# A change to a kernel

A Trainium2 kernel in raw Bass. Each change is traced through the code before it is run; then its result is given, and at the end why.

## The inputs

From the reference program:

~~~python
kernel_name = 'mk_cond_resid_d4_seqx_r4_e3e60c'
~~~

The reference program's inputs, by name, type and shape:

~~~text
x: float32 [8, 256, 1024]
itok_B_0_4: int32 [8]
condB_codebook: float32 [8]
itok_B_0_2: int32 [8]
itok_B_0_7: int32 [8]
L0_cond_weight: float32 [1024, 1024]
L0_cond_lora_A: float32 [5, 1024, 32]
L0_cond_lora_B_w: float32 [1024, 32]
L1_cond_weight: float32 [1024, 1024]
L1_cond_scale_log: float32 [1024, 8, 1]
L1_cond_lora_A: float32 [64, 1024]
L1_cond_lora_B: float32 [1024, 64]
L2_cond_W: float32 [1024, 1024]
L2_cond_lora_A: float32 [5, 1024, 32]
L2_cond_lora_B_w: float32 [1024, 32]
L3_cond_W: float32 [1024, 1024]
L3_cond_Wr: float32 [8, 1024]
L3_cond_A: float32 [8, 16, 1024]
L3_cond_B: float32 [8, 1024, 16]
~~~

## The kernel

This version passes the check below. Parts that the changes do not touch are left out, as marked.

~~~python
from contextlib import ExitStack
from math import factorial
import concourse.bass as bass
from concourse import mybir
ALU = mybir.AluOpType
ACT = mybir.ActivationFunctionType
AX = mybir.AxisListType
F32 = mybir.dt.float32
F32R = mybir.dt.float32r
I32 = mybir.dt.int32
U32 = mybir.dt.uint32
P = 128
# ... lines 13 to 18 left out
BANK = 512
class Chain:
    def __init__(self, eng, sem):
        self.eng, self.sem, self.n = eng, sem, 0
# ... lines 23 to 26 left out
def build(nc, x, lab0, codebook, lab2, lab7, W0, A0, B0, W1, scale_log, A1, B1, W2, A2, B2, W3, Wr, A3, B3, out):
    BATCH, SEQ, D = x.shape
    LABELS, _, R = A0.shape
    R1 = A1.shape[0]
    E, RE, _ = A3.shape
    ER = E * RE
    KT = D // P
    G1 = scale_log.shape[1]
    LEVELS = codebook.shape[0]
# ... lines 36 to 38 left out
    C_ALL = C_LOW2 + LABELS * R
    NR = ER + E
    assert (D, PER_BATCH, D // G1, ER, KT, LEVELS, R1, R) == (1024, 2, P, P, 8, 8, 64, 32)
    C_A = D + R
    B2_PASS = KT - 1
# ... lines 44 to 49 stand in the diff
    STEPS = ("M1", "E1", "E2", "M2", "M4", "M6", "M5", "F11", "M7", "F21", "F22", "M3", "F12")
    LEFT = ("A12", "A11", "A21", "A22", "S3", "S2", "S1", "S4")
    LEFT_FIRST = ("A12", "A11", "A21", "A22", "S2", "S1", "S3", "S4")
    SUMS = ("S1", "S3", "S2", "S4")
    COPIES = ("M1", "M6", "M5", "M7")
    OUTS = ("C11", "C21", "C22", "C12")
    def count(b, names, name, ahead=0):
        return b * len(names) + (ahead * len(names) + names.index(name) + 1)
    def left_count(b, name, ahead=0):
        if isinstance(b, int) and b == 0 and not ahead:
            return LEFT_FIRST.index(name) + 1
# ... lines 61 to 64 left out
    def right_count(op, k):
        return RIGHT.index((op, k)) + 1
    def sum_count(op, k):
        return 2 * k + ("T1", "T2").index(op) + 1
# ... lines 69 to 87 left out
    def thirds(width):
        part = -(-width // 6) * 2 if width < C_ALL else BANK
# ... lines 90 to 92 left out
    def splits(t):
        return t + 1
    with ExitStack() as ctx:
        def sb(name, shape, dt=F32):
            return ctx.enter_context(nc.sbuf_tensor(name, shape, dt))
        def sem(name):
            return ctx.enter_context(nc.semaphore(name))
        ident = sb("ident", [P, P])
        book = sb("book", [P, LEVELS])
        steps = sb("steps", [P, LEVELS])
# ... lines 103 to 112 left out
        def place(name, at, shape, dt=F32):
            with ExitStack() as spot:
                if at:
                    spot.enter_context(nc.sbuf_tensor(f"{name}_at", [P, at // 4], F32))
                return spot.enter_context(nc.sbuf_tensor(name, shape, dt))
        T_LO = 42240
# ... lines 119 to 123 left out
        ldelta = [place("ldelta0", T_LO + 37120, [P, D]), place("ldelta1", 196608, [P, D])]
        g, g_lo = place("g", 84480, [P, KT, C_LOW2]), place("g_lo", 84480, [P, KT, C_LOW2], F32R)
        scale, rscale = place("scale", 200704, [P, KT, G1]), place("rscale", 200960, [P, KT, G1])
        exp_t, exp_n = place("exp_t", 201216, [P, 2, KT, G1]), place("exp_n", 201728, [P, KT, G1], I32)
        bs = place("bs", 203776, [P, KT, 2 * R], F32R)
        bp = place("bp", 206080, [2 * R, C_ALL])
        a_hi, a_lo = place("a_hi", 121600, [P, D], F32R), place("a_lo", 125696, [P, D], F32R)
        bst = place("bst", 129792, [P, D], F32R)
# ... lines 132 to 138 stand in the diff
        ct4, ct4_lo = place("ct4", 154368, [P, HALF, HD]), place("ct4_lo", 154368, [P, HALF, HD], F32R)
        C_HI = {"T2": place("ct2_hi", 25856, [P, HALF, HD], F32R), "T3": place("ct3_hi", 34048, [P, HALF, HD], F32R),
                "T1": place("ct1_hi", 0, [P, HALF, HD], F32R), "T4": place("ct4_hi", 8192, [P, HALF, HD], F32R),
                "B22": place("cb22_hi", T_LO, [P, HALF, HD], F32R)}
        ring_hi = place("ring_hi", 137984, [P, 4, HALF, P], F32R)
# ... lines 144 to 180 left out
        PART_OF = {"M1": 0, "M6": 1, "M5": 2, "M7": 3, "C11": 0, "C12": 1, "C22": 2, "C21": 3}
# ... lines 182 to 201 left out
        def row(n, rows=slice(0, P), width=D):
            return a_t[rows, n, 0:width]
# ... lines 204 to 207 left out
        acc = ctx.enter_context(nc.psum_tensor("acc", [P, 2, 3 * BANK], F32))
        aux = ctx.enter_context(nc.psum_tensor("aux", [P, 2 * BANK], F32))
        BANKS = {"X": acc[:, 0, 0:BANK], "E1": acc[:, 0, BANK:BANK + 2 * E_W], "Y": acc[:, 0, 2 * BANK:3 * BANK],
                 "W": acc[:, 1, 0:BANK], "Z": acc[:, 1, BANK:2 * BANK], "E2": acc[:, 1, 2 * BANK:2 * BANK + 2 * E_W]}
        E_BANK = (BANKS["E1"], BANKS["E2"])
# ... lines 213 to 220 left out
        AUX_MIX = aux[:, P:3 * P]
        AUX_GATED = (aux[:, BANK + 2 * P:BANK + 3 * P], aux[:, 3 * P:4 * P])
# ... lines 223 to 225 left out
        small_in, tables_in, a3_in, a2_in = sem("small_in"), sem("tables_in"), sem("a3_in"), sem("a2_in")
# ... lines 227 to 248 left out
        w_split = sem("w_split")
        b2_hd, b2_done = sem("b2_hd"), sem("b2_done")
        u_hd, u_sum, u_done = sem("u_hd"), sem("u_sum"), sem("u_done")
        a1_zero, a1_hd, a1_done = sem("a1_zero"), sem("a1_hd"), sem("a1_done")
        b1_t, b1_hd, b1_done = sem("b1_t"), sem("b1_hd"), sem("b1_done")
        tables = sem("tables")
        ld_done = sem("ld_done")
        ld_ready = sem("ld_ready")
# ... lines 257 to 263 stand in the diff
        bp_part = sem("bp_part")
        bp_added = sem("bp_added")
        vb_hd, vb_done, vb_zero = sem("vb_hd"), sem("vb_done"), sem("vb_zero")
        zeroed, eyed = sem("zeroed"), sem("eyed")
# ... lines 268 to 283 left out
        logits_seen, x_seen, room_seen = sem("logits_seen"), sem("x_seen"), sem("room_seen")
        r_done = sem("r_done")
        d_ready, e_ready = sem("d_ready"), sem("e_ready")
        hg_ready, g_tr, g_hd, g_split = sem("hg_ready"), sem("g_tr"), sem("g_hd"), sem("g_split")
# ... lines 288 to 293 stand in the diff
            return w.rearrange("(k p) i -> p k i", p=P)
        def table_count(stage, k):
            return KT * stage + k + 1
        def wait_used(eng, p, k):
# ... lines 298 to 301 left out
        def a_block(m, ks=slice(0, KT)):
            return a_t[:, ks, 0:D].rearrange("p k (a f) -> p k a f", a=QUARTERS)[:, :, :, bass.ds(m * Q, Q)]
        def quartered(w):
            return w.rearrange("p k (a q) -> p k a q", a=QUARTERS)
        FIRST, SECOND = slice(0, HALF), slice(HALF, KT)
        def c_raw(name, p):
            m, ks = {"A11": (p, FIRST), "S2": (p, FIRST), "A12": (p, SECOND), "S4": (p, SECOND),
                     "A21": (HALF + p, FIRST), "S3": (HALF + p, FIRST), "D22": (HALF + p, FIRST),
                     "A22": (HALF + p, SECOND), "S1": (HALF + p, SECOND)}[name]
            return a_block(m, ks)
        def c_left(name, p):
            slot = C_LEFT.index((name, p)) % 4
# ... lines 314 to 320 left out
        def w3_at(k):
            return acc[:, 1, 0:D] if k % 2 else aux[:, :]
# ... lines 323 to 326 left out
        def _(sp):
            def load_w2(t):
                if t >= 2:
                    sp.wait_ge(w_split, splits(t - 2))
                sp.dma_start(w_st[:, t % 2], slices(W2)[:, :, t * P:(t + 1) * P]).then_inc(w_in[t % 2], 16)
            def load_w1(n):
                sp.dma_start(row(n), W1[n * P:(n + 1) * P, :]).then_inc(w1_in[n], 16)
            for k in range(KT):
                sp.dma_start(g[:, :, k * P:(k + 1) * P], slices(W3)[:, :, k * P:(k + 1) * P]).then_inc(w3_in[k], 16)
                if k == 0:
                    sp.dma_start(w_st[:, 0, 0:2], slices(W2)[:, 0:2, 0:P]).then_inc(first_in, 16)
                if k == 1:
                    sp.dma_start(w_st[:, 0, 2:KT], slices(W2)[:, 2:KT, 0:P]).then_inc(w_in[0], 16)
                    sp.wait_ge(wr_clear, 1)
                    for a in range(QUARTERS):
                        sp.dma_start(wr_st[a * Q:a * Q + E],
                                     Wr.rearrange("e (k a q) -> a e k q", a=QUARTERS, q=Q)[a]).then_inc(wr_in, 16)
                if k == 3:
                    sp.dma_start(a3_st, A3.rearrange("e r d -> (e r) d")).then_inc(a3_in, 16)
                if k == 6:
                    sp.dma_start(row(3, slice(0, R1)), A1).then_inc(a1_in, 16)
            load_w2(1)
            sp.dma_start(b1_raw, B1.rearrange("(k p) r -> p k r", p=P)).then_inc(lora_in, 16)
            sp.dma_start(book[:], codebook.rearrange("(a c) -> a c", a=1).to_broadcast([P, LEVELS])).then_inc(tables_in, 16)
            sp.dma_start(scale[:], scale_log.rearrange("(k p) g a -> p k (g a)", p=P)).then_inc(tables_in, 16)
            load_w1(0)
            load_w1(1)
            sp.dma_start(b2_raw, B2.rearrange("(k p) r -> p k r", p=P)).then_inc(small_in, 16)
# ... lines 355 to 357 left out
            sp.dma_start(labi[0:1, 0:BATCH], lab0.rearrange("(a c) -> a c", a=1)).then_inc(small_in, 16)
            sp.dma_start(labi[0:1, BATCH:], lab2.rearrange("(a c) -> a c", a=1)).then_inc(small_in, 16)
            sp.dma_start(lab7i[:], lab7.rearrange("(a c) -> a c", a=1).to_broadcast([P, BATCH])).then_inc(small_in, 16)
            sp.wait_ge(a1_done, 1)
            load_w1(3)
            load_w2(4)
            sp.wait_ge(b2_done, 1)
            load_w1(4)
            load_w2(5)
            sp.wait_ge(b1_t, 1)
            load_w1(5)
            load_w2(6)
            sp.wait_ge(a3_t, 2)
# ... lines 371 to 383 stand in the diff
                    sp.dma_start(dst[a * Q:(a + 1) * Q].rearrange("r (c f) -> r c f", c=QUARTERS),
                                 x_rows[bass.ds(row, P), f0:f0 + D // QUARTERS].rearrange("(c r) f -> r c f", r=Q)
                                 ).then_inc(landed, 16)
            def store(b, name, c=slice(0, HD), after=0):
                rows, c0 = b * (2 * P) + (0, P)[name[1] == "2"], (0, HD)[name[2] == "2"]
                sp.wait_ge(out_ready, count(b, OUTS, name) + after)
                sp.dma_start(out_rows[bass.ds(rows, P), c0 + c.start:c0 + c.stop],
                             parts[PART_OF[name]][:, c]).then_inc(out_done[PART_OF[name]], 16)
            sp.wait_ge(c_step, nth(C_STEPS, "V1b"))
            for e in range(E):
                sp.dma_start(b3_raw[:, :, e], B3[e].rearrange("(k p) r -> p k r", p=P)).then_inc(b3_in, 16)
            load_x(0, x_first, x_first_in)
            sp.wait_ge(c_step, nth(C_STEPS, "M6", HALF - 1))
            load_x(P)
            for l in range(LABELS):
                for a in range(QUARTERS):
                    sp.dma_start(a0_raw[a * Q:(a + 1) * Q, :, l * R:(l + 1) * R],
                                 A0[l].rearrange("(a k q) r -> a q k r", a=QUARTERS, q=Q)[a]).then_inc(a0_in, 16)
            sp.wait_ge(x_tr, 4)
            load_x(2 * P)
            def pair_io(b, ahead):
                if ahead > 0:
                    sp.wait_ge(x_tr, b * 4 + 6)
                    load_x(b * (2 * P) + 3 * P)
                store(b, "C11")
                if ahead > 1:
                    sp.wait_ge(x_tr, b * 4 + 8)
# ... lines 411 to 418 left out
            with sp.Fori(0, BATCH - 2) as b:
# ... lines 420 to 422 left out
            for i in range(4):
                sp.wait_ge(out_done[i], 16 * (BATCH + (i == PART_OF["C12"])))
        @block.gpsimd
        def _(pool):
            def add_eye(tile, m):
                return pool.tensor_tensor(tile[:, m, :], tile[:, m, :], ident[:], ALU.add)
# ... lines 429 to 442 left out
            def eye_delta(n):
                pool.wait_ge(v_ready, n + 1)
                at = ldelta[n % 2][:, n * P:(n + 1) * P]
                pool.tensor_tensor(at, at, ident[:], ALU.add).then_inc(ld_eye, 1)
            def eye_w0(k):
                pool.wait_ge(w0_in[k], 32)
                at = w0_raw[:, k, k * P:(k + 1) * P]
                pool.tensor_tensor(at, at, ident[:], ALU.add).then_inc(w0_eye, 1)
# ... lines 451 to 455 left out
            eye_w2(1)
            for n in range(4):
                eye_w2(n + 2)
                eye_delta(n)
# ... lines 460 to 468 stand in the diff
            def select(c, label_, src, c0, ks):
                pool.tensor_copy(sel_raw[:, ks, c:c + R], src[:, ks, bass.ds(label_ * R + c0, R)]).then_inc(sel_ready, 1)
            def select_both(l0, l2, ks=slice(0, KT)):
                select(0, l0, a0_raw, 0, ks)
                select(R, l2, ce, NR, ks)
            def twice(ap, rows):
                return ap.unsqueeze(1).to_broadcast([rows, 2, ap.shape[-1]])
# ... lines 476 to 481 left out
            def left_sums(b):
                pool.wait_ge(l_split, count(b, LEFT, "A22"))
                pool.sem_inc(room_seen, 1)
                left_sum("S1", "A21", "A22", ALU.add)
# ... lines 486 to 494 left out
            for p in range(HALF):
                pool.wait_ge(c_split, nth(C_LEFT, "A22", p))
                c_left_sum("S1", "A21", "A22", p, ALU.add)
# ... lines 498 to 508 left out
            pool.wait_ge(a0_in, 16 * LABELS * QUARTERS)
# ... lines 510 to 534 left out
        def _(act):
            act.sem_inc(acc_free, 2)
            def w_high(t, src, dst=None):
                dst = w_hi[:, t % 2] if dst is None else dst
                act.copy(dst, src).then_inc(w_hi_done, 1)
            def w2_high(t):
                act.wait_ge(w_eye, t + 1)
                w_high(t, w_st[:, t % 2])
# ... lines 543 to 569 left out
            act.mul(bst[0:R1], aux[0:R1, :], 0.5).then_inc(b1_hd, 1)
            act.wait_ge(small_in, 64)
            act.mul(bs[:, :, 0:R], b2_raw, 0.5).then_inc(b2_hd, 1)
            def copy_delta(n):
                act.wait_ge(ld_done, n + 1)
# ... lines 575 to 580 stand in the diff
                for gr in range(G1):
                    at = a_t[:, n, gr * P:(gr + 1) * P]
                    act.activation(at, at, ACT.Copy, scale=rscale[:, n, gr:gr + 1]).then_inc(n_ready, 1)
            def evacuate(dst, slot, row0, rows, width):
                parts = thirds(width)
                part = parts[0][1]
                banks = acc[row0:row0 + rows, slot, :].rearrange("p (n c) -> p n c", n=3)
                even = 3 if width == 3 * part else 2
                last = act.copy(dst[:, 0:even * part].rearrange("p (n c) -> p n c", n=even), banks[:, 0:even, 0:part])
                if even == 2:
                    last.then_inc(acc_part, 1)
                    last = act.copy(dst[:, 2 * part:width], banks[:, 2, 0:width - 2 * part])
                last.then_inc(acc_free, 1)
            def w2_step(t):
# ... lines 595 to 603 stand in the diff
                evacuate(g[:, m, :], p % 2, 0, P, C_LOW2)
            def out_a(n):
                p = pass_of(KT + n)
                act.wait_ge(acc_done, p + 1)
                evacuate(a_t[:, n, :], p % 2, 0, P, C_A)
            def w0_high(k):
# ... lines 610 to 665 stand in the diff
                if at >= 4:
                    before, q_ = C_LEFT[at - 4]
                    act.wait_ge(c_step, nth(C_STEPS, C_LAST_USE[before], q_))
                if name[0] != "A":
                    act.wait_ge(c_sum, nth(C_SUMS, name, p))
                act.copy(quartered(c_left(name, p)[0]), c_raw(name, p)).then_inc(c_hd, 1)
            def next_left_high(at):
                c_left_high(*C_LEFT[at])
            def table_high(kind, k):
                end = 2048 * (k + 1) if kind == "m" else 16384 + 4 * C_W * (k + 1)
                wait_used(act, 2 * KT, min(KT - 1, (end - 1) // (4 * C_LOW2)))
                dst, src_ = {"m": (m_hi[:, k], c_block(("B11", "B21")[k // HALF], k % HALF)),
                             "g": (x_hi[:, k, 0:NR], g[:, k, D:C_LOW2]),
                             "a": (x_hi[:, k, NR:], a2_raw[:, k, :])}[kind]
                act.copy(dst, src_).then_inc(table_hd, 1)
            def c_copy(dst, n, name, p, after, cols=slice(0, HD)):
# ... lines 682 to 696 left out
            act.wait_ge(a2_in, 16 * LABELS)
# ... lines 698 to 705 left out
            for p in range(HALF):
                c_copy(c12[:, p], C_X[p], "M1", p, "M1")
                next_left_high(4 * p + 4)
                if p == 0:
                    act.wait_ge(table_split, len(C_TABLES))
                    act.mul(ub[:, :, 0:R], a_t[:, :, D:C_A], 0.5).then_inc(u_hd, 1)
                    act.mul(ub[:, FIRST, 2 * R:3 * R], a_t[:, FIRST, D:C_A], -0.5).then_inc(u_hd, 1)
                    act.wait_ge(u_sum, 1)
                    act.mul(ub[:, SECOND, 2 * R:3 * R], a_t[:, SECOND, D:C_A], 0.5).then_inc(u_hd, 1)
# ... lines 715 to 733 left out
            def left_high(b, name, ahead=0):
                if name[0] == "A":
                    act.wait_ge(x_tr, b * 4 + (ahead * 4 + ("A11", "A12", "A21", "A22").index(name) + 1))
# ... lines 737 to 762 left out
            def others_high(ks):
                act.copy(e_all[:, ks, EH:E_W], ce[:, ks, 0:NR]).then_inc(e_hd, 1)
            def sel_high(ks=slice(0, KT)):
                act.copy(e_all[:, ks, 0:EH], sel_raw[:, ks, :]).then_inc(e_hd, 1)
# ... lines 767 to 777 left out
            for half in range(2):
                act.copy(b3_hi[half][:], aux[:, half * HD:(half + 1) * HD]).then_inc(b3_hd, 1)
            act.wait_ge(c_added, nth(C_ADDED, "V2"))
            for half in range(2):
                act.copy(c_hi[half * 2 * R:half * 2 * R + R, :], bp[0:R, C_LOW2:C_ALL]).then_inc(vb_hd, 1)
# ... lines 783 to 924 left out
        def _(dve):
            link = Chain(dve, dve_chain)
            def w_low(t, src, count, dst=None, high=None):
                dst, high = (w_lo[:, t % 2], w_hi[:, t % 2]) if dst is None else (dst, high)
                dve.wait_ge(w_hi_done, count)
                dve.tensor_tensor(dst, src, high.bitcast(F32), ALU.subtract).then_inc(w_split, 1)
# ... lines 931 to 936 left out
            for k in range(KT):
# ... lines 938 to 944 left out
                if k == 1:
                    w_low(0, w_st[:, 0, 2:KT], 1, w_lo[:, 0, 2:KT], w_hi[:, 0, 2:KT])
                    dve.wait_ge(wr_in, 16 * QUARTERS)
                    dve.transpose(wr_tr[:].rearrange("p k q -> p (k q)").bitcast(U32),
                                  wr_st[:].rearrange("p k q -> p (k q)").bitcast(U32)).then_inc(wr_t, 1)
# ... lines 950 to 964 left out
            dve.scalar_tensor_tensor(out=bst[R1:2 * R1], in0=aux[0:R1, :], scalar=0.5,
                                     in1=bst[0:R1].bitcast(F32), op0=ALU.mult, op1=ALU.subtract).then_inc(b1_done, 1)
# ... lines 967 to 976 left out
            def th(j):
                return thr[:, j:j + 1]
            link(dve.tensor_tensor(th(1), th(1), th(3), ALU.min))
            link(dve.tensor_tensor(th(5), th(5), th(3), ALU.max))
            link(dve.tensor_tensor(th(0), th(0), th(1), ALU.min))
            link(dve.tensor_tensor(th(6), th(6), th(5), ALU.max))
            link(dve.tensor_scalar(th(2), th(2), th(1), th(3), ALU.max, ALU.min))
            link(dve.tensor_scalar(th(4), th(4), th(3), th(5), ALU.max, ALU.min))
            xs, n_f, r_, p_ = scale[:], rscale[:], exp_t[:, 0], exp_t[:, 1]
            link(dve.tensor_scalar(xs, xs, EXP_LOW, EXP_HIGH, ALU.max, ALU.min))
            link(dve.tensor_scalar(n_f, xs, LOG2E, ROUND, ALU.mult, ALU.add))
            link(dve.tensor_scalar(n_f, n_f, ROUND, None, ALU.subtract))
            link(dve.scalar_tensor_tensor(out=r_, in0=n_f, scalar=-LN2_HIGH, in1=xs, op0=ALU.mult, op1=ALU.add))
            link(dve.scalar_tensor_tensor(out=r_, in0=n_f, scalar=-LN2_LOW, in1=r_, op0=ALU.mult, op1=ALU.add))
            link(dve.tensor_scalar(p_, r_, 1.0 / factorial(EXP_TERMS), None, ALU.mult))
            for d in range(EXP_TERMS - 1, 0, -1):
                link(dve.scalar_tensor_tensor(out=p_, in0=p_, scalar=1.0 / factorial(d), in1=r_,
                                              op0=ALU.add, op1=ALU.mult))
            link(dve.tensor_scalar(p_, p_, 1.0, None, ALU.add))
            link(dve.tensor_scalar(n_f, n_f, 127.0, float(1 << 23), ALU.add, ALU.mult))
            link(dve.tensor_copy(exp_n[:], n_f))
            link(dve.tensor_tensor(xs, p_, exp_n[:].bitcast(F32), ALU.mult))
            dve.reciprocal(rscale[:], xs).then_inc(tables, 1)
            def labels():
# ... lines 1001 to 1003 left out
                link(dve.tensor_scalar(labf[:, nb:], labf[:, 0:nb], 0.0, float(LABELS), ALU.is_lt, ALU.mult))
                link(dve.tensor_tensor(labf[:, 0:nb], labf[:, 0:nb], labf[:, nb:], ALU.add))
                link(dve.tensor_scalar(labf[:, 0:nb], labf[:, 0:nb], 0.0, LABELS - 1.0, ALU.max, ALU.min))
# ... lines 1007 to 1010 left out
                for b in range(BATCH):
                    last = dve.tensor_scalar(bias7[:, b, :], iota_f[:], lab7f[:, b:b + 1], 5.0, ALU.is_equal, ALU.mult)
                link(last)
            def split_b2():
# ... lines 1015 to 1034 stand in the diff
                dve.tensor_tensor(row(x), row(x), ldelta[x % 2][:], ALU.add).then_inc(v_ready, 1)
            def add_bp(rows, slot, psum_rows, width):
                for bank, (c0, c1) in enumerate(thirds(width)):
                    last = dve.tensor_tensor(bp[rows, c0:c1], acc[psum_rows, slot, bank * BANK:bank * BANK + c1 - c0],
                                             bp[rows, c0:c1], ALU.add)
                    if bank < 2:
# ... lines 1041 to 1107 stand in the diff
            def c_left_low(at):
                name, p = C_LEFT[at]
                hi, lo = c_left(name, p)
                dve.wait_ge(c_hd, at + 1)
                dve.tensor_tensor(quartered(lo), c_raw(name, p), quartered(hi).bitcast(F32), ALU.subtract).then_inc(c_split, 1)
            def table_low(kind, k):
                dve.wait_ge(table_hd, C_TABLES.index((kind, k)) + 1)
                dst, src_, high = {"m": (m_lo[:, k], c_block(("B11", "B21")[k // HALF], k % HALF), m_hi[:, k]),
                                   "g": (x_lo[:, k, 0:NR], g[:, k, D:C_LOW2], x_hi[:, k, 0:NR]),
                                   "a": (x_lo[:, k, NR:], a2_raw[:, k, :], x_hi[:, k, NR:])}[kind]
# ... lines 1118 to 1129 left out
            def low_rank_low(ks, c, scalar, n):
                dve.wait_ge(u_hd, n)
                dve.scalar_tensor_tensor(out=ub[:, ks, c + R:c + 2 * R], in0=a_t[:, ks, D:C_A], scalar=scalar,
                                         in1=ub[:, ks, c:c + R].bitcast(F32), op0=ALU.mult,
                                         op1=ALU.subtract).then_inc(u_done, 1)
            def c_add(name, p, dst, n, step, other):
                dve.wait_ge(c_step, nth(C_STEPS, step, p))
                dve.wait_ge(c_copied, nth(C_COPIED, other, p))
                src_ = {"M1": c12, "U2": c12, "U3": c21}[other][:, p]
                add_or_take(dst[:, p], c_bank(n), src_, ALU.add, c_added)
            def add_low_rank(name):
                dve.wait_ge(c_copied, nth(C_COPIED, name))
                c0, c1 = C_V_COLS[name]
                add_or_take(bp[0:R, c0:c1], c_bank(C_V[name])[0:R, 0:c1 - c0], bp[0:R, c0:c1], ALU.add, c_added)
# ... lines 1144 to 1176 left out
            def turn_block(h, src_):
                for half in range(2):
                    ks = slice(half * HALF, (half + 1) * HALF)
# ... lines 1180 to 1182 left out
            def x_turn(b, h, ahead=0):
                dve.wait_ge(x_in, b * (32 * QUARTERS) + 16 * QUARTERS * (2 * ahead + h))
# ... lines 1185 to 1231 left out
            for n in range(8):
# ... lines 1233 to 1235 left out
                if n == 5:
                    dve.wait_ge(x_first_in, 16 * QUARTERS)
# ... lines 1238 to 1245 left out
            for lead in (R, 3 * R):
                rows = slice(lead, lead + R)
                dve.tensor_copy(c_hi[rows, :].rearrange("p (l c) -> p l c", l=LABELS),
                                ident[rows, rows].unsqueeze(1).to_broadcast([R, LABELS, R])).then_inc(vb_done, 1)
            dve.memset(c_lo[R:2 * R].bitcast(F32), 0.0).then_inc(vb_done, 1)
            for half in range(2):
                dve.wait_ge(b3_hd, half + 1)
# ... lines 1253 to 1294 left out
            def pair(b, first, ahead):
                def done(name):
                    dve.wait_ge(step_done, count(b, STEPS, name))
                def v_copy(h):
                    dve.wait_ge(second_copied, b * 2 + (h + 1))
                    sums = (w.unsqueeze(1).to_broadcast([P, 2, 2 * R]) for w in (E_BANK[h][:, 0:EH], hl[h][:, 0:EH]))
                    dve.tensor_tensor(v_sb[:], *sums, ALU.add).then_inc(v_out, 1)
# ... lines 1302 to 1331 left out
                def gated(h):
# ... lines 1333 to 1341 left out
                    dve.tensor_tensor(hg[:], hl[h][:, EH:EH + ER].rearrange("p (e r) -> p e r", e=E),
                                      g0.unsqueeze(2).to_broadcast([P, E, RE]), ALU.mult).then_inc(hg_ready, 1)
                def out(name, bank, step, copied, c=slice(0, HD)):
                    done(step)
                    dve.wait_ge(part_copied, count(b, COPIES, copied))
                    part = parts[PART_OF[name]][:, c]
                    dve.tensor_tensor(part, BANKS[bank][:, c], part, ALU.add).then_inc(out_ready, 1)
# ... lines 1349 to 1352 left out
                if first:
# ... lines 1354 to 1382 left out
                    dve.wait_ge(l_split, LEFT.index("S4") + 1)
# ... lines 1384 to 1438 left out
        def _(pe):
            def turn_tile(dst, src):
                return pe.transpose(dst, src, ident[0:src.shape[0], 0:src.shape[0]])
            WIDTHS = (C_LOW2, C_A)
            def tile_of(stage, k, at, slot, pairs, banks=(0, 1, 2), low=None):
                pe.wait_ge(h_ready, table_count(stage, k))
                for n, (a, b) in enumerate(pairs):
                    if n == 2 and low is not None:
                        pe.wait_ge(w_split, low)
                    for bank in banks:
                        c0, c1 = thirds(WIDTHS[stage])[bank]
                        last = pe.matmul(acc[0:a.shape[-1], slot, bank * BANK:bank * BANK + c1 - c0],
                                         a[:, k, :], b[:, k, c0:c1], start=(at == 0 and n == 0),
                                         stop=(at == KT - 1 and n == len(pairs) - 1), skip_group_check=True)
                if 2 in banks:
                    last.then_inc(h_used if at < KT - 1 else acc_done, 1)
# ... lines 1455 to 1459 left out
            def turn_w3(k):
# ... lines 1461 to 1463 left out
                for n in [n for n in range(KT) if n != k] + [k]:
                    if n == k:
                        pe.wait_ge(w3_eye, k + 1)
                    last = turn_tile(w3_at(k)[:, n * P:(n + 1) * P], g[:, n, k * P:(k + 1) * P])
                last.then_inc(w3_t, 1)
            def first_tile(k):
                for n, (a, b) in enumerate(((w_hi, hg_hi), (w_lo, hg_hi), (w_hi, hg_lo))):
                    if n == 0:
                        pe.wait_ge(split_hi, k + 1)
                    elif n == 1:
                        pe.wait_ge(first_lo, 1)
                        if k >= 2:
                            pe.wait_ge(w_split, 1)
# ... lines 1477 to 1486 left out
            def turn_a3(tiles):
                for bank in tiles:
                    k0, k1 = a3_tiles[bank]
                    for k in range(k0, k1):
                        last = turn_tile(a3_at(bank, k0, k1)[:, k - k0, 0:ER], a3_st[:, k * P:(k + 1) * P])
                last.then_inc(a3_t, 1)
            for _ in range(BRIDGE):
                turn_tile(acc[:, 0, 2 * BANK:2 * BANK + P], ident[:])
# ... lines 1495 to 1515 left out
            def turn_b1():
                pe.wait_ge(lora_in, 16)
                pe.wait_ge(h_ready, KT)
                for n in range(KT):
                    last = pe.transpose(aux[0:R1, n * P:(n + 1) * P], b1_raw[:, n], ident[:])
                last.then_inc(b1_t, 1)
            def delta(n):
                if n == 0:
                    pe.wait_ge(b1_done, 1)
# ... lines 1525 to 1553 stand in the diff
                else:
                    pe.wait_ge(w_split, splits(t))
                pe.wait_ge(acc_free, p + 1)
                for k in range(KT):
                    if (p, k) == B1_AT:
# ... lines 1559 to 1566 stand in the diff
                    delta(DELTA_FIRST[p])
                if p == B2_PASS:
                    pe.wait_ge(b2_done, 1)
                    pe.wait_ge(acc_free, p + 1)
                    small_pass(0, p)
                    continue
# ... lines 1573 to 1575 left out
            def three(dst, a, b, start=False, stop=False):
                (ah, al), (bh, bl) = a, b
                for n, (p, q) in enumerate(((ah, bh), (ah, bl), (al, bh))):
                    last = pe.matmul(dst, p, q, start=start and n == 0, stop=stop and n == 2, skip_group_check=True)
                return last
# ... lines 1581 to 1584 left out
            def c_product(n, name, p, op, step, start=False):
                pe.wait_ge(c_split, nth(C_LEFT, name, p))
                hi, lo = c_left(name, p)
                for k in range(HALF):
                    if op in ("B11", "B21"):
                        if p == 0:
                            pe.wait_ge(table_split, C_TABLES.index(("m", k if op == "B11" else HALF + k)) + 1)
                    elif p == 0:
                        pe.wait_ge(c_right_split, nth(C_RIGHT, op, k))
                    last = three(c_bank(n), (hi[:, k, :], lo[:, k, :]), (c_right_hi(op, k), c_right_lo(op, k)),
                                 start=start and k == 0)
                last.then_inc(c_step, 1)
            def c_others(n, name, p, half):
                pe.wait_ge(c_split, nth(C_LEFT, name, p))
                hi, lo = c_left(name, p)
                for k in range(HALF):
                    at = half * HALF + k
                    if p == 0:
                        pe.wait_ge(table_split, C_TABLES.index(("a", at)) + 1)
                    last = three(c_bank(n)[:, 0:C_W], (hi[:, k, :], lo[:, k, :]), (x_hi[:, at], x_lo[:, at]),
                                 start=at == 0)
                last.then_inc(c_step, 1)
            def low_rank(n, step, c, parts_of):
                for at, (k, hi, lo) in enumerate(parts_of):
# ... lines 1609 to 1611 left out
                    last = pe.matmul(c_bank(n)[0:R, 0:width], ub[:, k, c:c + R], lo, start=False, stop=at == KT - 1,
                                     skip_group_check=True)
                last.then_inc(c_step, 1)
# ... lines 1615 to 1654 left out
            for k in range(KT):
                last = turn_tile(aux[:, k * P:(k + 1) * P], b3_raw[:, k].rearrange("p e r -> p (e r)"))
            last.then_inc(b3_t, 1)
# ... lines 1658 to 1672 left out
            def pair(b, first, ahead):
                def product(bank, name, op, ks, start=False, c=slice(0, HD)):
                    slot = SLOT[name]
                    for k in ks:
# ... lines 1677 to 1680 left out
                        last = three(BANKS[bank][:, c], (left_hi[:, slot, k, :], left_lo[:, slot, k, :]),
                                     (right_hi(op, k)[:, c], right_lo(op, k)[:, c]), start=start and k == 0)
                    return last
                def others(h, ks):
                    for k in ks:
# ... lines 1686 to 1690 left out
                        last = pe.matmul(E_BANK[h][:, 0:E_W], left_lo[:, slot, k % HALF, :], e_all[:, k, 0:E_W],
                                         start=False, stop=False, skip_group_check=True)
                    return last
                def finish(bank, h, half, c=slice(0, HD)):
                    cols, at = slice(half * HD + c.start, half * HD + c.stop), BANKS[bank][:, c]
# ... lines 1696 to 1699 left out
                def turn_v(h):
                    pe.wait_ge(v_out, b * 2 + (h + 1))
                    turn_tile(aux_at(h, 0), v_sb[:].rearrange("p u c -> p (u c)")).then_inc(v_tr, 1)
                def mix(h=None):
                    pe.wait_ge(v_split, h + 1 if first else b * 2 + 2)
                    pe.wait_ge(tsel_ready, b * 2 + 2)
                    at, rows = (aux_at(h, 1), vt[:, h]) if first else (AUX_MIX, vt[:].rearrange("p h r -> p (h r)"))
                    pe.matmul(at, tsel_h[:], rows, start=True, stop=False, skip_group_check=True)
                    pe.matmul(at, tsel_l[:], rows, start=False, stop=True, skip_group_check=True).then_inc(mix_done, 1)
                def correct_others(h):
# ... lines 1710 to 1714 left out
                    if first:
                        at = E_BANK[h][:, EH:E_W]
# ... lines 1717 to 1720 left out
                    at = E_BANK[h].rearrange("p (u c) -> p u c", u=2)[:, :, EH:]
                    pe.matmul(at, vm[:, h], vbe[:], start=False, stop=True, skip_group_check=True).then_inc(r_done, 1)
                def turn_g(h):
                    pe.wait_ge(hg_ready, b * 2 + (h + 1))
                    turn_tile(gated_at(first, h), hg[:].rearrange("p e r -> p (e r)")).then_inc(g_tr, 1)
                def wait_left(name):
                    pe.wait_ge(l_split, left_count(b, name))
                def wait_out(name):
                    if not first:
                        pe.wait_ge(out_ready, b * len(OUTS) + (OUTS.index(name) + 1 - len(OUTS)))
# ... lines 1731 to 1819 left out
~~~

## The check

Each version is built for the chip and then run in the instruction-level simulator with its race detector on. The run must end, and the outputs must be finite and agree with the reference within bounds. A version can fail by a data race, a semaphore race, a deadlock, NaN or inf, wrong values, a read of memory that it has not written, or a refusal by the build. The simulator fills memory that was never written with NaN and refuses most reads of bytes that still belong to an earlier tile. The race detector takes semaphore waits and drains, with what follows from them, as order. Queue order serves between TensorE's matmuls and transposes, except in the row-tile case below; on another engine it does not order a compute instruction's write after an earlier compute instruction's read, whatever the distance. It also counts as data races, when nothing orders them, two engines on one PSUM bank and 32-partition quadrant, reads included; two matmuls from different row tiles of one tiling mode into one bank and quadrant; and two Pool instructions in which different Q7 cores both read or both write the same 16 partitions, the cores being counted from each operand's start partition. A wait on an engine's compute instruction covers its earlier compute instructions. Most reads of SBUF or PSUM bytes last written under another tensor's name are refused, padding included.

## Change 1, to the kernel above

~~~diff
--- before.py
+++ after.py
@@ -44,6 +44,7 @@
     HALF = KT // 2
     HD = D // 2
     Q = 32
+    NEST = (6, 5, 4, 3)
     QUARTERS = P // Q
     EH, E_W = 2 * R, 2 * R + NR
     C_W = NR + LABELS * R
@@ -132,7 +133,8 @@
         qtmp = place("qtmp", 133888, [P, KT, P])
         w_hi, w_lo = place("w_hi", 137984, [P, 2, KT, P], F32R), place("w_lo", 146176, [P, 2, KT, P], F32R)
         w_st = place("w_st", 154368, [P, 2, KT, P])
-        a2_raw = place("a2_raw", 154368, [P, KT, LABELS * R])
+        wq, wt = place("wq", 154368, [P, D]), place("wt", 158464, [P, KT, P])
+        a2_raw = place("a2_raw", 121600, [P, KT, LABELS * R])
         a_t = place("a_t", 162816, [P, KT, C_A])
         ct2, ct2_lo = place("ct2", 121600, [P, HALF, HD]), place("ct2_lo", 121600, [P, HALF, HD], F32R)
         ct1, ct1_lo = place("ct1", 129792, [P, HALF, HD]), place("ct1_lo", 129792, [P, HALF, HD], F32R)
@@ -257,7 +259,9 @@
         ld_eye = sem("ld_eye")
         v_ready = sem("v_ready")
         n_ready = sem("n_ready")
+        dq_step, dq_added = sem("dq_step"), sem("dq_added")
         w1e_done = sem("w1e_done")
+        rows_out, wq_in = [sem(f"rows_out{n}") for n in range(KT)], sem("wq_in")
         w1_t = sem("w1_t")
         dve_chain = sem("dve_chain")
         b3_t, b3_hd, b3_done = sem("b3_t"), sem("b3_hd"), sem("b3_done")
@@ -288,6 +292,7 @@
         GLINKS = 11
         WARM, BRIDGE = 14, 5
         E_FIRST, SEL_FIRST = 2, 2
+        w1_rows = nc.dram_tensor("w1_rows", [KT, P, D], F32).ap()
         x_rows = x.rearrange("b s d -> (b s) d")
         out_rows = out.rearrange("b s d -> (b s) d")
         def slices(w):
@@ -371,13 +376,42 @@
             load_w1(6)
             load_w2(7)
             load_w1(7)
-            sp.wait_ge(w_split, splits(KT - 1))
-            for l in range(LABELS):
-                sp.dma_start(a2_raw[:, :, l * R:(l + 1) * R], A2[l].rearrange("(k p) r -> p k r", p=P)).then_inc(a2_in, 16)
+            def rows_away(n):
+                sp.wait_ge(w1e_done, n + 1)
+                for c in range(QUARTERS):
+                    sp.dma_start(w1_rows[n].rearrange("(a r) (c f) -> c r a f", r=Q, c=QUARTERS)[c],
+                                 row(n, slice(c * Q, (c + 1) * Q)).rearrange("r (a f) -> r a f", a=QUARTERS)
+                                 ).then_inc(rows_out[n], 16)
+            def rows_back(n):
+                sp.wait_ge(rows_out[n], 16 * QUARTERS)
+                if n == 0:
+                    sp.wait_ge(w_split, splits(KT - 2))
+                else:
+                    sp.wait_ge(w1_t, 2 * n)
+                sp.dma_start(wq[:], w1_rows[n]).then_inc(wq_in, 16)
+            rows_away(0)
+            rows_back(0)
+            rows_away(1)
+            rows_away(2)
+            rows_away(3)
+            rows_back(1)
             for k in range(KT):
                 wait_used(sp, KT, k)
                 sp.dma_start(w0_raw[:, k, 0:D], W0[k * P:(k + 1) * P, :]).then_inc(w0_in[k], 16)
                 sp.dma_start(w0_raw[:, k, D:C_A], B0[k * P:(k + 1) * P, :]).then_inc(w0_in[k], 16)
+            rows_away(4)
+            rows_back(2)
+            rows_away(5)
+            rows_back(3)
+            rows_back(4)
+            rows_away(6)
+            rows_back(5)
+            sp.wait_ge(ld_done, KT)
+            for l in range(LABELS):
+                sp.dma_start(a2_raw[:, :, l * R:(l + 1) * R], A2[l].rearrange("(k p) r -> p k r", p=P)).then_inc(a2_in, 16)
+            rows_away(7)
+            rows_back(6)
+            rows_back(7)
             def load_x(row, dst=x_st, landed=x_in):
                 for a in range(QUARTERS):
                     f0 = a * (D // QUARTERS)
@@ -460,9 +494,10 @@
             eye_w2(6)
             eye_w2(7)
             eye_delta(4)
+            eye_delta(5)
             for k in range(KT):
                 eye_w0(k)
-            for n in (5, 6, 7):
+            for n in (6, 7):
                 eye_delta(n)
             def label(which, b):
                 return pool.value_load(labu[0:1, bass.ds(b + which * BATCH, 1)], min_val=0, max_val=LABELS - 1)
@@ -575,6 +610,11 @@
                 if n >= 2:
                     act.wait_ge(w1e_done, n - 1)
                 act.copy(ldelta[n % 2][:], aux[:, :]).then_inc(ld_ready, 1)
+            def raise_(n, j):
+                for h in range(2):
+                    ks = slice(h * HALF, (h + 1) * HALF)
+                    act.wait_ge(dq_step, 2 * (n * len(NEST) + NEST.index(j)) + h + 1)
+                    act.add(q[:, ks], q[:, ks], steps[:, j - 1:j]).then_inc(dq_added, 1)
             def normalise(n):
                 act.wait_ge(v_ready, n + 1)
                 act.wait_ge(tables, 1)
@@ -595,9 +635,9 @@
                 act.wait_ge(acc_done, pass_of(t - 2) + 1)
                 w2_high(t)
             def w1_high(n):
-                act.wait_ge(w1_t, n + 1)
+                act.wait_ge(w1_t, 2 * (n + 1))
                 act.wait_ge(acc_done, pass_of(KT + n - 2) + 1)
-                w_high(n, aux[:, :].rearrange("p (k o) -> p k o", k=KT))
+                w_high(n, wt[:])
             def out_g(m):
                 p = pass_of(m)
                 act.wait_ge(acc_done, p + 1)
@@ -610,56 +650,87 @@
                 act.wait_ge(w0_eye, k + 1)
                 wait_used(act, KT, k)
                 act.copy(hg_hi[:, k, 0:C_A], w0_raw[:, k, 0:C_A]).then_inc(split_hi, 1)
+            out_g(0)
+            w2_step(2)
             copy_delta(0)
-            w2_step(2)
-            out_g(0)
             normalise(0)
+            raise_(0, 6)
             copy_delta(1)
+            raise_(0, 5)
             w2_step(3)
+            raise_(0, 4)
             out_g(1)
+            raise_(0, 3)
             normalise(1)
+            raise_(1, 6)
+            raise_(1, 5)
+            w2_step(4)
+            raise_(1, 4)
+            out_g(2)
+            raise_(1, 3)
             copy_delta(2)
-            w2_step(4)
-            out_g(2)
+            normalise(2)
+            raise_(2, 6)
             w2_step(5)
+            raise_(2, 5)
             out_g(3)
-            normalise(2)
+            raise_(2, 4)
+            raise_(2, 3)
             copy_delta(3)
+            normalise(3)
             w2_step(6)
+            raise_(3, 6)
             out_g(4)
-            normalise(3)
+            raise_(3, 5)
+            raise_(3, 4)
+            raise_(3, 3)
             copy_delta(4)
+            normalise(4)
             w2_step(7)
             out_g(5)
+            for j in NEST:
+                raise_(4, j)
+            copy_delta(5)
             out_g(6)
-            normalise(4)
-            copy_delta(5)
+            normalise(5)
+            w1_high(0)
             act.wait_ge(acc_done, B2_PASS + 1)
             evacuate(bp[R:2 * R, :], B2_PASS % 2, 0, R, C_LOW2)
-            w1_high(0)
-            for k in range(6):
+            raise_(5, 6)
+            raise_(5, 5)
+            copy_delta(6)
+            raise_(5, 4)
+            w0_high(0)
+            raise_(5, 3)
+            for k in range(1, 5):
                 w0_high(k)
-            out_g(7)
-            for k in range(6, KT):
+            normalise(6)
+            for k in range(5, KT):
                 w0_high(k)
             w1_high(1)
-            normalise(5)
+            out_g(7)
+            raise_(6, 6)
+            raise_(6, 5)
+            copy_delta(7)
+            raise_(6, 4)
+            w1_high(2)
             out_a(0)
-            copy_delta(6)
-            w1_high(2)
+            raise_(6, 3)
+            normalise(7)
+            raise_(7, 6)
+            raise_(7, 5)
+            w1_high(3)
             out_a(1)
-            w1_high(3)
-            normalise(6)
+            raise_(7, 4)
+            raise_(7, 3)
+            w1_high(4)
             out_a(2)
-            copy_delta(7)
-            w1_high(4)
+            w1_high(5)
             out_a(3)
-            normalise(7)
-            w1_high(5)
+            w1_high(6)
             out_a(4)
-            w1_high(6)
+            w1_high(7)
             out_a(5)
-            w1_high(7)
             out_a(6)
             def c_left_high(name, p):
                 at = C_LEFT.index((name, p))
@@ -1015,20 +1086,49 @@
                 dve.wait_ge(b2_hd, 1)
                 dve.scalar_tensor_tensor(out=bs[:, :, R:], in0=b2_raw, scalar=0.5, in1=bs[:, :, 0:R].bitcast(F32),
                                          op0=ALU.mult, op1=ALU.subtract).then_inc(b2_done, 1)
-            def quantise(x, part, steps_=None):
+            def nest(x, *js):
+                for j in js:
+                    for h in range(2):
+                        ks = slice(h * HALF, (h + 1) * HALF)
+                        n = a_t[:, x, 0:D].rearrange("p (k i) -> p k i", k=KT)[:, ks]
+                        if j == NEST[0]:
+                            dve.wait_ge(n_ready, G1 * x + HALF * (h + 1))
+                            if x:
+                                dve.wait_ge(w1e_done, x)
+                            dve.tensor_scalar(q[:, ks], n, th(j), steps[:, j:j + 1], ALU.is_gt, ALU.mult).then_inc(dq_step, 1)
+                            continue
+                        dve.wait_ge(dq_added, 2 * (x * len(NEST) + NEST.index(j + 1)) + h + 1)
+                        step = dve.scalar_tensor_tensor(out=q[:, ks], in0=n, scalar=th(j), in1=q[:, ks],
+                                                        op0=ALU.is_gt, op1=ALU.mult)
+                        if j in NEST:
+                            step.then_inc(dq_step, 1)
+                        else:
+                            link(step)
+            def plain(x, j):
                 n = a_t[:, x, 0:D].rearrange("p (k i) -> p k i", k=KT)
-                if part == 0:
-                    dve.wait_ge(n_ready, G1 * (x + 1))
-                    link(dve.tensor_scalar(q[:], n, th(0), steps[:, 0:1], ALU.is_gt, ALU.mult))
-                for j in steps_ or ((1, 2), (3, 4), (5, 6))[part]:
-                    link(dve.tensor_scalar(qtmp[:], n, th(j), steps[:, j:j + 1], ALU.is_gt, ALU.mult))
+                link(dve.tensor_scalar(qtmp[:], n, th(j), steps[:, j:j + 1], ALU.is_gt, ALU.mult))
+                if j:
                     link(dve.tensor_tensor(q[:], q[:], qtmp[:], ALU.add))
-                if part == 2:
-                    link(dve.scalar_tensor_tensor(out=n, in0=q[:], scalar=book[:, 0:1],
-                                                  in1=scale[:, x, :].unsqueeze(2).to_broadcast([P, KT, P]),
-                                                  op0=ALU.add, op1=ALU.mult))
-                    dve.wait_ge(ld_eye, x + 1)
-                    dve.tensor_tensor(row(x), row(x), ldelta[x % 2][:], ALU.add).then_inc(w1e_done, 1)
+                else:
+                    link(dve.scalar_tensor_tensor(out=q[:], in0=qtmp[:], scalar=book[:, 0:1], in1=q[:],
+                                                  op0=ALU.add, op1=ALU.add))
+            def finish_w1(x):
+                dve.wait_ge(ld_eye, x + 1)
+                at = row(x).rearrange("p (a k q) -> p k a q", a=QUARTERS, q=Q)
+                for k in range(KT):
+                    last = dve.scalar_tensor_tensor(
+                        out=at[:, k], in0=q[:, k].rearrange("p (a q) -> p a q", a=QUARTERS), scalar=scale[:, x, k:k + 1],
+                        in1=ldelta[x % 2][:, k * P:(k + 1) * P].rearrange("p (a q) -> p a q", a=QUARTERS),
+                        op0=ALU.mult, op1=ALU.add)
+                last.then_inc(w1e_done, 1)
+            def turn_w1(n):
+                dve.wait_ge(w_split, splits(KT + n - 1))
+                dve.wait_ge(wq_in, 16 * (n + 1))
+                for half in range(2):
+                    ks = slice(half * HALF, (half + 1) * HALF)
+                    dve.transpose(wt[:].rearrange("p k (c r) -> p c k r", r=Q)[:, :, ks].bitcast(U32),
+                                  wq[:].rearrange("p (c k q) -> p c k q", c=QUARTERS, q=Q)[:, :, ks].bitcast(U32)
+                                  ).then_inc(w1_t, 1)
             def add_delta(x):
                 dve.wait_ge(w1_in[x], 16)
                 dve.wait_ge(ld_ready, x + 1)
@@ -1041,67 +1141,92 @@
                         last.then_inc(bp_part, 1)
                 last.then_inc(bp_added, 1)
             def w1_low(n):
-                w_low(n, aux[:, :].rearrange("p (k o) -> p k o", k=KT), KT + n + 1)
+                w_low(n, wt[:], KT + n + 1)
             def w0_low(k):
                 dve.wait_ge(split_hi, KT + k + 1)
                 dve.tensor_tensor(hg_lo[:, k, 0:C_A], w0_raw[:, k, 0:C_A], hg_hi[:, k, 0:C_A].bitcast(F32),
                                   ALU.subtract).then_inc(h_ready, 1)
             w2_low(2)
+            split_b2()
             add_delta(0)
-            split_b2()
-            quantise(0, 0)
-            quantise(0, 1)
+            nest(0, 6, 5)
+            add_delta(1)
+            nest(0, 4, 3, 2)
+            plain(0, 1)
             w2_low(3)
-            add_delta(1)
-            quantise(0, 2)
-            quantise(1, 0)
+            plain(0, 0)
+            finish_w1(0)
+            nest(1, 6, 5, 4, 3, 2)
             w2_low(4)
-            quantise(1, 1)
             add_delta(2)
-            quantise(1, 2)
+            plain(1, 1)
+            plain(1, 0)
+            finish_w1(1)
+            nest(2, 6, 5, 4, 3, 2)
             w2_low(5)
-            quantise(2, 0)
-            quantise(2, 1)
             add_delta(3)
+            plain(2, 1)
+            plain(2, 0)
+            finish_w1(2)
+            nest(3, 6, 5)
             w2_low(6)
-            quantise(2, 2)
-            quantise(3, 0)
-            quantise(3, 1)
+            nest(3, 4, 3, 2)
+            add_delta(4)
+            plain(3, 1)
+            plain(3, 0)
+            finish_w1(3)
+            nest(4, 6, 5)
             w2_low(7)
-            add_delta(4)
-            quantise(3, 2)
-            quantise(4, 0)
+            nest(4, 4, 3, 2)
+            turn_w1(0)
+            add_delta(5)
+            plain(4, 1)
+            plain(4, 0)
+            finish_w1(4)
+            w1_low(0)
+            turn_w1(1)
+            nest(5, 6, 5)
             dve.wait_ge(acc_free, 2 + B2_PASS + 1)
             dve.wait_ge(acc_part, B2_PASS + 1)
             add_bp(slice(R, 2 * R), B2_PASS % 2, slice(R, 2 * R), C_LOW2)
-            w1_low(0)
+            add_delta(6)
+            nest(5, 4)
             w0_low(0)
+            nest(5, 3)
             w0_low(1)
-            quantise(4, 1, (3,))
+            nest(5, 2)
             w0_low(2)
             w0_low(3)
-            quantise(4, 1, (4,))
-            for k in range(HALF, KT):
-                w0_low(k)
+            plain(5, 1)
+            w0_low(4)
+            w0_low(5)
+            plain(5, 0)
+            w0_low(6)
+            w0_low(7)
+            finish_w1(5)
             w1_low(1)
-            add_delta(5)
-            quantise(4, 2)
-            quantise(5, 0)
+            turn_w1(2)
+            nest(6, 6, 5, 4)
+            add_delta(7)
             w1_low(2)
-            quantise(5, 1)
-            add_delta(6)
+            nest(6, 3, 2)
+            turn_w1(3)
+            plain(6, 1)
+            plain(6, 0)
+            finish_w1(6)
+            nest(7, 6, 5, 4)
             w1_low(3)
-            quantise(5, 2)
-            quantise(6, 0)
-            quantise(6, 1)
+            nest(7, 3, 2)
+            turn_w1(4)
+            plain(7, 1)
+            plain(7, 0)
+            finish_w1(7)
             w1_low(4)
-            add_delta(7)
-            quantise(6, 2)
-            quantise(7, 0, (1,))
+            turn_w1(5)
             w1_low(5)
-            quantise(7, 1, (2, 3, 4))
+            turn_w1(6)
             w1_low(6)
-            quantise(7, 2)
+            turn_w1(7)
             w1_low(7)
             def add_or_take(dst, a, b, op, sem_):
                 dve.tensor_tensor(dst, a, b, op).then_inc(sem_, 1)
@@ -1525,29 +1650,17 @@
                     pe.wait_ge(a1_zero, 1)
                     pe.wait_ge(a1_done, 1)
                     pe.wait_ge(a1_hd, 2)
-                elif n < 6:
+                else:
                     pe.wait_ge(ld_ready, n)
-                else:
-                    pe.wait_ge(w_split, splits(KT + 2 * n - 11))
                 for a, first in ((a_hi, True), (a_lo, False)):
                     for bank in range(2):
                         cols = slice(bank * BANK, (bank + 1) * BANK)
                         last = pe.matmul(aux[:, cols], bst[:, n * P:(n + 1) * P], a[:, cols], start=first, stop=not first,
                                          skip_group_check=True)
                 last.then_inc(ld_done, 1)
-            def turn_w1(n):
-                pe.wait_ge(w1e_done, n + 1)
-                if n in (0, 2, 4):
-                    pe.wait_ge(ld_ready, 6 + n // 2)
-                else:
-                    pe.wait_ge(w_split, splits(KT + n - 1))
-                for k in range(KT):
-                    last = turn_tile(aux[:, k * P:(k + 1) * P], a_t[:, n, k * P:(k + 1) * P])
-                last.then_inc(w1_t, 1)
-            DELTA_FIRST = {3: 2, 4: 3, 5: 4, 7: 5}
-            DELTA_AT = {(1, 3): 0, (1, 6): 1, (10, 0): 6, (12, 0): 7}
+            DELTA_FIRST = {3: 2, 4: 3, 5: 4, 6: 5, 7: 6, 9: 7}
+            DELTA_AT = {(1, 3): 0, (1, 6): 1}
             B1_AT = (1, 0)
-            TURN_W1_AT = {p: (5 if p in (KT + 2, KT + 4) else 3) for p in range(KT, 2 * KT)}
             def one_pass(stage, p, t):
                 if p == 1:
                     pe.wait_ge(w_hi_done, t + 1)
@@ -1559,8 +1672,6 @@
                         turn_b1()
                     if (p, k) in DELTA_AT:
                         delta(DELTA_AT[p, k])
-                    if TURN_W1_AT.get(p) == k:
-                        turn_w1(p - KT)
                     tile_of(stage, k, k, p % 2, three_pairs(stage, t % 2), low=splits(t) if (p, k) == (1, 0) else None)
             for p in range(1, 2 * KT + 1):
                 if p in DELTA_FIRST:
~~~

### Trace

1. Hunks in order.
 - `NEST = (6, 5, 4, 3)`: a list of quantiser levels.
 - `w_st` gains aliases: `wq` at 154368 and `wt` at 158464, 4096 bytes each. `a2_raw` moves from 154368 to 121600.
 - New semaphores `dq_step`, `dq_added`, `rows_out[n]`, `wq_in`, and a DRAM tensor `w1_rows` [8,128,1024].
 - SP: `rows_away`/`rows_back` interleaved with W0 and A2 loads.
 - Pool: `eye_delta(5)` moves before `eye_w0`.
 - ACT: `raise_` adds steps to `q`; `w1_high` reads `wt`; new order.
 - DVE: `nest`, `plain`, `finish_w1`, `turn_w1` replace `quantise`; new order.
 - PE: `turn_w1` removed; deltas 5, 6, 7 precede passes 6, 7, 9.

2. Arithmetic of the quantiser. `nest` forms (n>t6)·s6, ACT adds s5, DVE multiplies by (n>t5), and so on to t2. This equals the sum of steps only if thresholds ascend. `link(dve.tensor_scalar(th(2), th(2), th(1), th(3), ALU.max, ALU.min))` and its companions make th0..th6 monotone. `plain(x,1)` adds s1's term; `plain(x,0)` adds s0's term and `book[:, 0:1]`. All seven steps are counted once.

3. Counts on `q`. Per x there are 4·2 increments of `dq_step` and 8 of `dq_added`. For x=0, j=6, h=0, raise waits 1; nest j=5 waits `dq_added` 1. For x=7, j=2, h=1: 2(28+3)+2=64, the last increment. Each side's write follows the other's access. The first write for x>0 waits `w1e_done, x`, so `finish_w1(x-1)` has finished reading `q`. `plain` is linked throughout. ACT's per-partition bias from `steps` is a legal pointer operand by the Trainium skill's ScalarE page, and `dq_step` follows the DVE writes of `steps`.

4. Layout of the transpose. `finish_w1` writes row[(c r), a·256+k·32+q] = W[(c r), k, (a q)]. `rows_away` maps row partition c·32+r, column a·256+f to DRAM row a·32+r, column c·256+f; both sides are [32,4,256]. `wq` partition (a r) then holds columns (c,k,q). A DVE 32×32 transpose, which the VectorE page allows only in such blocks, puts `wt[(a q), k, (c r)]` = W[(c r),k,(a q)]. That is what the old PE transpose left in `aux`. Both views of a half are [128,4,4,32].

5. Bytes of `wq` and `wt`. `w_st` slot 0 is 154368–158464, slot 1 is 158464–162560. Is slot 0 still in use at `rows_back(0)`? Its last tile is t=6, and `splits(KT - 2)`=7 covers it. Slot 1's last is t=7; `turn_w1(0)` waits 8. Later, `turn_w1(n)` waits KT+n, meaning `w1_low(n-1)` finished, which itself waited for ACT's read. `rows_back(n)` waits `w1_t, 2 * n`, both halves of the earlier turn. `wq_in` therefore never has two DMAs in flight.

6. DRAM order. `rows_back` waits `rows_out[n]` at 64, all four DMAs, so the read follows the writes as the DMA page demands. Row n of `a_t` is overwritten by `out_a(n)`; that follows `acc_done`, which follows `w1_high(n)`, `w1_t`, `wq_in` and `rows_out[n]`. The read out is thus finished.

7. `ldelta` and `aux`. `copy_delta(n)` waits `w1e_done, n - 1`, so slot n%2 was consumed by `finish_w1(n-2)`. `delta(n)` waits `ld_ready, n`, so ACT has emptied `aux`. With the PE turns gone nothing else printed uses `aux` between.

8. `add_bp` now runs after `w1_low(0)`. Formerly pass 9's `w_split` wait implied that DVE had finished reading acc slot 1. Can pass 9 now write slot 1 under that read? `acc_free` 10 only proves ACT's evacuation. But pass 9 is stage 1, and its first `tile_of` waits `h_ready, table_count(1, 0)`=9, raised by `w0_low(0)`, which stands after `add_bp` on DVE. A wait on an engine's compute instruction covers its earlier compute instructions, so the bank conflict is excluded.

9. Deadlock, early trip. ACT `out_g(0)`, `w2_step(2)` need pass 0. `copy_delta(0)` needs delta 0 in pass 1, delta 1 needs `ld_ready` 1. `raise_(0,5)` precedes `w2_step(3)`; DVE reaches nest(0,5) after `add_delta(0)`. `add_delta(1)` needs `copy_delta(1)`, before `raise_(0,5)`. `raise_(0,3)` needs pass 1 only.

10. Middle trip. `turn_w1(0)` needs `w_split` 8 and `wq_in` 16, both ready after `w2_low(7)`. `add_delta(5)` needs delta 5 before pass 6, needing `ld_ready` 5. `finish_w1(4)` needs `ld_eye` 5. `w1_low(0)` needs `w1_high(0)`, after `out_g(6)` (pass 6) and `normalise(5)`. Pass 7 needs delta 6, `ld_ready` 6, `acc_free` 8=2+out_g 0..5. DVE's `acc_free` 10 comes from `out_g(6)` and the evacuation. SP reaches W0 after `w1_t` 2; pass 8 needs `w_split` 8 and `acc_free` 9. `finish_w1(5)` needs `ld_eye` 6.

11. Last trips. `copy_delta(7)` needs delta 7 before pass 9 (`ld_ready` 7) and `w1e_done` 6. `w1_high(3)` needs `w1_t` 8 and acc_done 11; pass 10 needs `acc_free` 11, met by `out_g(7)`. SP `rows_back(4)` waits `w1_t` 8, then `rows_away(6)` waits 7 finishes, which DVE gives before `w1_low(3)`. `turn_w1(6)` needs `rows_back(6)` after `rows_away(7)`, `w1e_done` 8, done earlier. No cycle appears.

12. `a2_raw`. The old slot of at most 8448 bytes limits it, and LABELS·R a multiple of 32 gives at most 8192: 121600–129792, over `a_hi` and `a_lo`. `ld_done, KT` ends their matmul reads. It now shares bytes with `ct2` rather than `ct4`; the lines writing `ct2` against the "a" table reads are left out, so nothing is concluded.

13. Weighing: the riskiest changed access is pass 9 over acc slot 1, closed by the `h_ready` wait; the unseen `ct2` order is the remaining doubt. The forecast is a pass.

Verdict before the run: it passes the check (chance of passing: 75 in 100).

### Result

The version passed the check. It also gave the right result on a Trainium2 chip.

## Why change 1 passed

A near version failed with a semaphore race:

~~~text
SemaphoreRace: SP (I-125) waits for semaphore $185 rows_out >= 128, which can be met by SP (I-110) (incremented it to 80), SP (I-111) (incremented it to 96), SP (I-112) (incremented it to 112), SP (I-113) (incremented it to 128) and also by SP (I-120) (incremented it to 208), SP (I-121) (incremented it to 224), SP (I-122) (incremented it to 240), SP (I-123) (incremented it to 256): on hardware the wait may pass after either.
~~~

From that version to this one:

~~~diff
--- before.py
+++ after.py
@@ -262,5 +262,5 @@
         dq_step, dq_added = sem("dq_step"), sem("dq_added")
         w1e_done = sem("w1e_done")
-        rows_out, wq_in = sem("rows_out"), sem("wq_in")
+        rows_out, wq_in = [sem(f"rows_out{n}") for n in range(KT)], sem("wq_in")
         w1_t = sem("w1_t")
         dve_chain = sem("dve_chain")
@@ -382,7 +382,7 @@
                     sp.dma_start(w1_rows[n].rearrange("(a r) (c f) -> c r a f", r=Q, c=QUARTERS)[c],
                                  row(n, slice(c * Q, (c + 1) * Q)).rearrange("r (a f) -> r a f", a=QUARTERS)
-                                 ).then_inc(rows_out, 16)
+                                 ).then_inc(rows_out[n], 16)
             def rows_back(n):
-                sp.wait_ge(rows_out, 16 * QUARTERS * (n + 1))
+                sp.wait_ge(rows_out[n], 16 * QUARTERS)
                 if n == 0:
                     sp.wait_ge(w_split, splits(KT - 2))
~~~

The riskiest spot is `rows_back(1)`. SP issues `rows_away(1)`, `rows_away(2)` and `rows_away(3)` before it, four DMAs each, so up to twelve stores may be in flight when `w1_rows[1]` is to be read.

In the near version they shared one `rows_out`. Counting 16 per DMA, `rows_away(1)` supplies 80 to 128, matching I-110 to I-113. `rows_away(3)` supplies 208 to 256, matching I-120 to I-123. The wait `16 * QUARTERS * (n + 1)` is 128 at n=1. That the message's wait is this one, and its increments those two batches, is a mapping by these values.

The Trainium skill's DMA page gives the rule: DMAs complete independently, and when several in flight share a semaphore, later ones can fill the count of an earlier one. The wait could then pass while part of row 1 had not landed.

Here `rows_out[n]` has one semaphore per row. Only the four DMAs of row n increment it, and `sp.wait_ge(rows_out[n], 16 * QUARTERS)` asks for all 64, so nothing else can meet it. `wq_in` can stay shared: for n above 0, `rows_back(n)` first waits for `w1_t` at `2 * n`, which follows the previous `wq_in` wait.

The trace in hindsight. Step 6 decided it: 64 on `rows_out[n]` is exactly that row's four DMAs, though the step did not weigh a shared semaphore. Step 5 closed the same risk for `wq_in`.

One statement is false. Step 9 says "`raise_(0,3)` needs pass 1 only"; it also waits for `dq_step` 7 and 8, which `nest(0, 4, 3, 2)` supplies at j=3, and that closes no cycle.

Step 12 left the order of `ct2` against the `a2_raw` reads to left-out lines; the simulator run and the chip result show no failure there. Steps 8 and 10 took the pass numbering partly from calls not printed.

To carry over. When a change issues several batches of DMAs before waiting for an earlier batch, check that each increment of the wait's semaphore that the wait does not count is ordered after the wait, or after the increments that it counts.
